# Fused cross-attention and sparse top-2 MoE block in raw Bass: pipelined attention and shared expert, on-chip routing lists, gathered expert pass

A Trainium2 kernel in raw Bass, reviewed for correctness before it was run.

## The reference

~~~python
import numpy as np
import jax
import jax.numpy as jnp
def _softmax(x, axis=-1):
    return jax.nn.softmax(x, axis=axis)
def _gelu(x):
    return jax.nn.gelu(x, approximate=True)
def _silu(x):
    return jax.nn.silu(x)
def _sigmoid(x):
    return jax.nn.sigmoid(x)
def _layernorm(x, axis=-1, eps=1e-05):
    m = jnp.mean(x, axis=axis, keepdims=True)
    v = jnp.var(x, axis=axis, keepdims=True)
    return (x - m) / jnp.sqrt(v + eps)
def _scatter_add(tgt, idx, src, axis=0):
    return tgt.at[idx].add(src)
def _segment_sum(src, seg, n):
    return jax.ops.segment_sum(src, seg, n)
kernel_name = 'mk_xattn_ffn_d1_seqx_r4_84614f'
def setup_inputs(seed: int=0):
    np.random.seed(seed)
    _w = jnp.asarray
    def _rec_inputs():
        import jax
        import jax.numpy as jnp
        _rk = jax.random.key(seed)
        x = 7.22e-05 + 1 * jax.random.normal(jax.random.fold_in(_rk, 1), (8, 512, 512), jnp.float32)
        _lenS = 512 - jax.random.randint(jax.random.fold_in(_rk, 7), (8,), 0, max(1, 512 // 4) + 1, jnp.int32)
        _lenS2 = 64 - jax.random.randint(jax.random.fold_in(_rk, 8), (8,), 0, max(1, 64 // 4) + 1, jnp.int32)
        _ctx_512P = jax.random.normal(jax.random.fold_in(_rk, 11), (8, 16, 128), jnp.float32)
        _ctx_512c = jax.random.dirichlet(jax.random.fold_in(_rk, 511), 0.3 * jnp.ones((16,), jnp.float32), (8, 64))
        _ctx_512t = jnp.einsum('bsk,bkd->bsd', _ctx_512c, _ctx_512P)
        _ctx_512t = _ctx_512t * jax.lax.rsqrt(jnp.mean(jnp.square(_ctx_512t)) + 1e-12) * 0.953939
        ctx_512 = -0.000514642 + 1.00011 * (_ctx_512t + 0.3 * jax.random.normal(jax.random.fold_in(_rk, 611), (8, 64, 128), jnp.float32))
        return (x, ctx_512)
    x, ctx_512 = _rec_inputs()
    def _L0_xattn_setup():
        import jax, jax.numpy as jnp
        import numpy as np
        B, S, H, NH, L = (2, 512, 512, 16, 128)
        HD = H // NH
        key = jax.random.key(seed)
        k1, k2, k3, k4, k5 = jax.random.split(key, 5)
        scale = 0.02
        return {'q': jax.random.normal(k1, (B, S, H), dtype=jnp.float32), 'latent_kv': jax.random.normal(k2, (B, S, L), dtype=jnp.float32), 'Wq': jax.random.normal(k3, (H, H), dtype=jnp.float32) * scale, 'Wkv_expand': jax.random.normal(k4, (2 * H, L), dtype=jnp.float32) * scale, 'Wout': jax.random.normal(k5, (H, H), dtype=jnp.float32) * scale}
    _L0_xattn_all = _L0_xattn_setup()
    _L0_xattn_in = {k: v for k, v in _L0_xattn_all.items() if k in ('Wq', 'Wkv_expand', 'Wout')}
    del _L0_xattn_all
    def _L0_ffn_setup():
        import jax, jax.numpy as jnp
        import numpy as np
        H = 512
        E = 8
        K = 2
        I = 256
        NS = 1
        B, S = (2, 512)
        key = jax.random.key(seed)
        ks = jax.random.split(key, 12)
        std = 0.02
        return {'hidden_states': jax.random.normal(ks[0], (B, S, H), dtype=jnp.float32), 'router_w': jax.random.normal(ks[1], (E, H), dtype=jnp.float32) * std, 'wg': jax.random.normal(ks[2], (E, H, I), dtype=jnp.float32) * std, 'wu': jax.random.normal(ks[3], (E, H, I), dtype=jnp.float32) * std, 'wd': jax.random.normal(ks[4], (E, I, H), dtype=jnp.float32) * std, 'sg_w': jax.random.normal(ks[5], (H, I * NS), dtype=jnp.float32) * std, 'sg_b': jnp.zeros((I * NS,), dtype=jnp.float32), 'su_w': jax.random.normal(ks[6], (H, I * NS), dtype=jnp.float32) * std, 'su_b': jnp.zeros((I * NS,), dtype=jnp.float32), 'sd_w': jax.random.normal(ks[7], (I * NS, H), dtype=jnp.float32) * std, 'sd_b': jnp.zeros((H,), dtype=jnp.float32)}
    _L0_ffn_all = _L0_ffn_setup()
    _L0_ffn_in = {k: v for k, v in _L0_ffn_all.items() if k in ('router_w', 'wg', 'wu', 'wd', 'sg_w', 'sg_b', 'su_w', 'su_b', 'sd_w', 'sd_b')}
    del _L0_ffn_all
    return {'x': x, 'ctx_512': ctx_512, 'L0_xattn_Wq': _L0_xattn_in['Wq'], 'L0_xattn_Wkv_expand': _L0_xattn_in['Wkv_expand'], 'L0_xattn_Wout': _L0_xattn_in['Wout'], 'L0_ffn_router_w': _L0_ffn_in['router_w'], 'L0_ffn_wg': _L0_ffn_in['wg'], 'L0_ffn_wu': _L0_ffn_in['wu'], 'L0_ffn_wd': _L0_ffn_in['wd'], 'L0_ffn_sg_w': _L0_ffn_in['sg_w'], 'L0_ffn_sg_b': _L0_ffn_in['sg_b'], 'L0_ffn_su_w': _L0_ffn_in['su_w'], 'L0_ffn_su_b': _L0_ffn_in['su_b'], 'L0_ffn_sd_w': _L0_ffn_in['sd_w'], 'L0_ffn_sd_b': _L0_ffn_in['sd_b']}
def reference(x, ctx_512, L0_xattn_Wq, L0_xattn_Wkv_expand, L0_xattn_Wout, L0_ffn_router_w, L0_ffn_wg, L0_ffn_wu, L0_ffn_wd, L0_ffn_sg_w, L0_ffn_sg_b, L0_ffn_su_w, L0_ffn_su_b, L0_ffn_sd_w, L0_ffn_sd_b):
    import jax
    import jax.numpy as jnp
    def _L0_xattn_ref(q, latent_kv, Wq, Wkv_expand, Wout):
        import jax, jax.numpy as jnp
        import numpy as np
        B, S, H, NH, L = (2, 512, 512, 16, 128)
        HD = H // NH
        b, sq, _ = q.shape
        sk = latent_kv.shape[1]
        qp = q @ Wq.T
        kv = latent_kv @ Wkv_expand.T
        k, v = jnp.split(kv, 2, axis=-1)
        qh = qp.reshape(b, sq, NH, HD).transpose(0, 2, 1, 3)
        kh = k.reshape(b, sk, NH, HD).transpose(0, 2, 1, 3)
        vh = v.reshape(b, sk, NH, HD).transpose(0, 2, 1, 3)
        inv_sqrt_d = 1.0 / jnp.sqrt(jnp.float32(HD))
        scores = jnp.einsum('bhqd,bhkd->bhqk', qh, kh) * inv_sqrt_d
        causal = jnp.tril(jnp.ones((sq, sk), dtype=bool))
        scores = jnp.where(causal, scores, jnp.finfo(scores.dtype).min)
        attn = jax.nn.softmax(scores, axis=-1)
        out = jnp.einsum('bhqk,bhkd->bhqd', attn, vh)
        out = out.transpose(0, 2, 1, 3).reshape(b, sq, H)
        return out @ Wout.T
    def _L0_ffn_ref(hidden_states, router_w, wg, wu, wd, sg_w, sg_b, su_w, su_b, sd_w, sd_b):
        import jax, jax.numpy as jnp
        import numpy as np
        H = 512
        E = 8
        K = 2
        I = 256
        NS = 1
        B, S = (2, 512)
        x = hidden_states.reshape(-1, H)
        T = x.shape[0]
        logits = x @ router_w.T
        scores, top_idx = jax.lax.top_k(logits, K)
        comb = jnp.zeros((T, E), dtype=x.dtype).at[jnp.arange(T)[:, None], top_idx].set(scores)
        g = jnp.einsum('td,edi->eti', x, wg)
        u = jnp.einsum('td,edi->eti', x, wu)
        h = jax.nn.silu(g) * u
        y = jnp.einsum('eti,eid->etd', h, wd)
        moe_out = jnp.einsum('etd,te->td', y, comb)
        se = jax.nn.silu(x @ sg_w + sg_b) * (x @ su_w + su_b) @ sd_w + sd_b
        out = (moe_out + se).reshape(hidden_states.shape)
        return out
    x = x + _L0_xattn_ref(_layernorm(x, axis=-1), ctx_512, L0_xattn_Wq, L0_xattn_Wkv_expand, L0_xattn_Wout)
    x = x + _L0_ffn_ref(_layernorm(x, axis=-1), L0_ffn_router_w, L0_ffn_wg, L0_ffn_wu, L0_ffn_wd, L0_ffn_sg_w, L0_ffn_sg_b, L0_ffn_su_w, L0_ffn_su_b, L0_ffn_sd_w, L0_ffn_sd_b)
    return x
_drawn_inputs = setup_inputs
def setup_inputs(seed=0):
    import zlib
    import numpy as np
    out = dict(_drawn_inputs(seed))
    spreads = {'L0_ffn_sg_b': (0.0, 0.8), 'L0_ffn_su_b': (0.0, 0.8), 'L0_ffn_sd_b': (0.0, 0.1)}
    factors = {'L0_xattn_Wq': 23.894}
    for name, (base, spread) in spreads.items():
        noise = np.random.default_rng([zlib.crc32(name.encode()), seed]).standard_normal(out[name].shape)
        drawn = base * np.exp(spread * noise) if base else spread * noise
        out[name] = jnp.asarray(drawn.astype(out[name].dtype))
    for name, factor in factors.items():
        out[name] = (out[name] * factor).astype(out[name].dtype)
    return out
~~~

## The kernel

A first version; none has passed the check yet.

The kernel runs layer norm, causal cross-attention over a 64-key context, a second layer norm, the shared expert and the router as one software pipeline over 32 token tiles, with each engine working several tiles apart. It then builds dense per-expert token lists on chip: one-hot top-2 masks are ranked by a triangular matmul, and one-hot matmuls place token numbers and weights into 72 slots. A second pipeline gathers normalised tokens per slot, runs the selected expert, and adds the weighted result to the output by accumulating DMA. Scratch for routing and the late expert weights reuse buffers that attention has finished with.

~~~python
import concourse.bass as bass
from concourse import mybir
from contextlib import ExitStack
F32 = mybir.dt.float32
I32 = mybir.dt.int32
U32 = mybir.dt.uint32
ALU = mybir.AluOpType
ACT = mybir.ActivationFunctionType
AX = mybir.AxisListType
P = 128
B, S, H = 8, 512, 512
NH, HD = 16, 32
SK, L = 64, 128
E, I = 8, 256
C = H // P
CI = I // P
PAIRS = NH // 2
HPC = P // HD
TPB = S // P
T = B * S // P
TOKENS = T * P
SLOTS = 2 * T + E
VW = HD + 1
EPS = 1e-5
BIG = 3.4e38
FAR = 8192.0
SCALE = float(HD) ** -0.5
AHEAD = 3
GU = C * 2 * I
WE = GU + CI * H
EARLY = 5
def xattn_moe(nc, x, ctxT, wqT, wkT, wvT, woT, routerT, experts, shared, sh_b, sd_b, out):
    xn_dram = nc.dram_tensor("normed_tokens", [TOKENS, H], F32, kind="Internal").ap()
    stack = ExitStack()
    with stack:
        def sb(name, shape, dt=F32):
            return stack.enter_context(nc.sbuf_tensor(name, shape, dt))
        def sem(name):
            return stack.enter_context(nc.semaphore(name))
        w_exp = sb("w_exp", [P, E, WE])
        w_sh = sb("w_sh", [P, WE])
        w_q = sb("w_q", [P, C, H])
        w_o = sb("w_o", [P, C, H])
        w_r = sb("w_r", [P, C, E])
        k_size = B * C * HPC * SK
        k_flat = w_exp[:, :, :].rearrange("p e w -> p (e w)")[:, E * WE - k_size:]
        k_bd = k_flat.rearrange("p (b c h k) -> p b c h k", b=B, c=C, h=HPC)
        v_bd = sb("v_bd", [P, B, PAIRS, 2, VW])
        ident = sb("ident", [P, P])
        sh_bias = sb("sh_bias", [P, 2 * I])
        sd_bias = sb("sd_bias", [P, H])
        mask = sb("mask", [P, SK])
        minus_half = sb("minus_half", [P, 1])
        ones_row = sb("ones_row", [1, P])
        x_in = sb("x_in", [P, 4, H])
        xn1 = sb("xn1", [P, H])
        xn1T = sb("xn1T", [P, C, P])
        qT = sb("qT", [P, C, P])
        probs = sb("probs", [P, NH, SK])
        probsT = sb("probsT", [P, PAIRS, P])
        attn = sb("attn", [P, NH, HD])
        attnT = sb("attnT", [P, C, P])
        x1 = sb("x1", [P, H])
        x1b = sb("x1b", [P, 2, H])
        xn2 = sb("xn2", [P, 2, H])
        xn2T = sb("xn2T", [P, C, P])
        gate_up = sb("gate_up", [P, 2 * I])
        tanh_g = sb("tanh_g", [P, I])
        hid = sb("hid", [P, I])
        hidT = sb("hidT", [P, CI, P])
        base = sb("base", [P, 2, H])
        stats = sb("stats", [P, 2, 6])
        moments = sb("moments", [P, 2, 2])
        rstd = sb("rstd", [P, 2, 2])
        recip = sb("recip", [P, NH])
        head_max = sb("head_max", [P, NH])
        logits = sb("logits", [P, T, E])
        gather_at = sb("gather_at", [P, SLOTS], U32)
        add_at = sb("add_at", [P, SLOTS], U32)
        weight_at = sb("weight_at", [P, SLOTS])
        expert_of = sb("expert_of", [1, SLOTS], I32)
        gather_now = sb("gather_now", [P, 4], U32)
        add_now = sb("add_now", [P, 2], U32)
        v_flat = v_bd[:, :, :, :, :].rearrange("p b r h w -> p (b r h w)")
        TE = T * E
        def scratch(n):
            return v_flat[:, n * TE:(n + 1) * TE]
        (eq, oneh1, oneh2, second, both, totals, ones_te, cum, before, rank_all, selected,
         steps128, rev) = [scratch(n) for n in range(13)]
        te = dict(t=T, e=E)
        small = sb("small", [P, 8 * T])
        picked = sb("picked", [P, 6, 2, T])
        picked_i = sb("picked_i", [P, 2, 2, T], I32)
        tri = xn1[:, 0:P]
        ones_pp = xn1[:, P:2 * P]
        iota_p = xn1[:, 2 * P:3 * P]
        iota_s = xn1[:, 3 * P:3 * P + SLOTS]
        token_no = small[:, 0:T]
        hot_lo = probs[:, :, :].rearrange("p h k -> p (h k)")[:, 0:4 * P].rearrange("p (n q) -> p n q", n=4)
        hot_hi = probsT[:, :, :].rearrange("p r q -> p (r q)")[:, 0:8 * SLOTS].rearrange(
            "p (n v s) -> p n v s", n=4, v=2)
        le_tab = x_in[0:1, :, :].rearrange("p a h -> p (a h)")[:, 0:SLOTS * E].rearrange("p (s e) -> p s e", e=E)
        y = base
        silu_g = tanh_g
        ctx_sb = x_in[:, 0:2, :].rearrange("p a h -> p (a h)").rearrange("p (b d k) -> p b d k", b=B, d=2)
        wk_sb = x_in[:, 2, :]
        wv_sb = x_in[:, 3, :]
        bias_rows = base[0:1, :, :]
        psum = stack.enter_context(nc.psum_tensor("psum", [P, 8, 512], F32))
        def bank(n, k=1):
            return psum[:, n:n + k, :].rearrange("p n w -> p (n w)")
        ctx_in = sem("ctx_in")
        wq_in, wo_in, wsh_in, experts_in, experts_late_in = [sem(n) for n in (
            "wq_in", "wo_in", "wsh_in", "experts_in", "experts_late_in")]
        const_made, const_ready, kv_zeroed = sem("const_made"), sem("const_ready"), sem("kv_zeroed")
        k_mm, bias_mm, v_mm, bias_copied, kv_copied, v_copied = [sem(n) for n in (
            "k_mm", "bias_mm", "v_mm", "bias_copied", "kv_copied", "v_copied")]
        x_loaded = [sem(f"x_loaded{i}") for i in range(4)]
        ln1_chain, ln1_var, ln1_rstd, ln2_chain, ln2_var, ln2_rstd, ln1_eps, ln2_eps = [sem(n) for n in (
            "ln1_chain", "ln1_var", "ln1_rstd", "ln2_chain", "ln2_var", "ln2_rstd", "ln1_eps", "ln2_eps")]
        xn1_ready, xn1T_mm, xn1T_ready, q_mm, qT_ready = [sem(n) for n in (
            "xn1_ready", "xn1T_mm", "xn1T_ready", "q_mm", "qT_ready")]
        scores_mm, masked, max_ready, shifted, probs_ready = [sem(n) for n in (
            "scores_mm", "masked", "max_ready", "shifted", "probs_ready")]
        probsT_mm, probsT_ready, av_mm, recip_ready, attn_ready = [sem(n) for n in (
            "probsT_mm", "probsT_ready", "av_mm", "recip_ready", "attn_ready")]
        attnT_mm, attnT_ready, proj_mm, x1_ready, x1b_ready = [sem(n) for n in (
            "attnT_mm", "attnT_ready", "proj_mm", "x1_ready", "x1b_ready")]
        xn2_ready, xn2T_mm, xn2T_ready, gu_mm, gu_ready, tanh_ready = [sem(n) for n in (
            "xn2_ready", "xn2T_mm", "xn2T_ready", "gu_mm", "gu_ready", "tanh_ready")]
        hid_chain, hid_ready, hidT_mm, hidT_ready, down_mm, base_ready = [sem(n) for n in (
            "hid_chain", "hid_ready", "hidT_mm", "hidT_ready", "down_mm", "base_ready")]
        xn2_stored = [sem(f"xn2_stored{i}") for i in range(2)]
        base_stored = [sem(f"base_stored{i}") for i in range(2)]
        route_const, route_chain, both_ready, rank_mm = [sem(n) for n in (
            "route_const", "route_chain", "both_ready", "rank_mm")]
        hot_ready, hot_used, list_mm, list_ready = [sem(n) for n in (
            "hot_ready", "hot_used", "list_mm", "list_ready")]
        gather_set, add_set = sem("gather_set"), sem("add_set")
        gathered = [sem(f"gathered{i}") for i in range(4)]
        xg_mm, xgT_ready, egu_mm, silu_ready, ehid_ready, ehidT_mm, ehidT_ready, edown_mm, y_ready, y_added = [
            sem(n) for n in ("xg_mm", "xgT_ready", "egu_mm", "silu_ready", "ehid_ready", "ehidT_mm",
                             "ehidT_ready", "edown_mm", "y_ready", "y_added")]
        def live(tile):
            return not isinstance(tile, int) or 0 <= tile < T
        def wait(eng, semaphore, value):
            if not isinstance(value, int) or value > 0:
                eng.wait_ge(semaphore, value)
        def over_tiles(eng, step, behind):
            for b in range(2):
                for j in range(TPB):
                    step(b, j)
            with eng.Fori(2, B) as b:
                for j in range(TPB):
                    step(b, j)
            for j in range(behind):
                step(B, j)
        def elive(tile):
            return not isinstance(tile, int) or 0 <= tile < SLOTS
        def over_list(eng, step, behind):
            for j in range(4):
                step(0, j)
            with eng.Fori(1, SLOTS // 4) as q:
                for j in range(4):
                    step(q, j)
            for j in range(behind):
                step(SLOTS // 4, j)
        block = stack.enter_context(nc.Block())
        @block.sync
        def _(sp):
            sp.dma_start(ctx_sb[:, :, 0, :], ctxT).then_inc(ctx_in, 16)
            sp.dma_start(ctx_sb[:, :, 1, :], ctxT).then_inc(ctx_in, 16)
            sp.dma_start(wk_sb, wkT).then_inc(ctx_in, 16)
            sp.dma_start(wv_sb, wvT).then_inc(ctx_in, 16)
            sp.dma_start(bias_rows[:, 0, :], sh_b).then_inc(ctx_in, 16)
            sp.dma_start(bias_rows[:, 1, :], sd_b).then_inc(ctx_in, 16)
            sp.dma_start(w_q[:, :, :], wqT).then_inc(wq_in, 16)
            sp.dma_start(w_r[:, :, :], routerT).then_inc(wq_in, 16)
            sp.wait_ge(v_mm, B)
            def step(b, j):
                tile = TPB * b + j
                wait(sp, x1_ready, tile - 3)
                sp.dma_start(x_in[:, j, :], x[bass.ds(tile * P, P), :]).then_inc(x_loaded[j], 16)
            def weights(b, j):
                if b == 0 and j == 1:
                    sp.dma_start(w_o[:, :, :], woT).then_inc(wo_in, 16)
                    sp.dma_start(w_sh[:, :], shared).then_inc(wsh_in, 16)
                if b == 1 and j == 0:
                    for e in range(EARLY):
                        sp.dma_start(w_exp[:, e, :], experts[:, e, :]).then_inc(experts_in, 16)
            for b in range(2):
                for j in range(TPB):
                    step(b, j)
                    weights(b, j)
            with sp.Fori(2, B) as b:
                for j in range(TPB):
                    step(b, j)
            sp.wait_ge(scores_mm, T)
            for e in range(EARLY, E):
                sp.dma_start(w_exp[:, e, :], experts[:, e, :]).then_inc(experts_late_in, 16)
        @block.gpsimd
        def _(pool):
            pool.memset(ident[:, :], 0.0).then_inc(const_made, 1)
            pool.memset(mask[:, :], BIG).then_inc(const_made, 1)
            pool.memset(minus_half[:, :], -0.5).then_inc(const_made, 1)
            pool.memset(ones_row[:, :], 1.0).then_inc(const_ready, 1)
            pool.wait_ge(const_made, 3)
            pool.affine_select(out=ident[:, :], in_=ident[:, :], compare_op=ALU.not_equal, fill=1.0, base=0,
                               pattern=[[-1, P]], channel_multiplier=1).then_inc(const_ready, 1)
            pool.affine_select(out=mask[:, :], in_=mask[:, :], compare_op=ALU.is_ge, fill=-BIG, base=0,
                               pattern=[[-1, SK]], channel_multiplier=1).then_inc(const_ready, 1)
            pool.memset(k_flat, 0.0).then_inc(kv_zeroed, 1)
            def inv_std(which, tile, var, eps_added, out_sem):
                pool.wait_ge(var, tile + 1)
                pool.tensor_scalar(rstd[:, which, 0:1], moments[:, which, 1:2], EPS, None, ALU.add).then_inc(eps_added, 1)
                pool.wait_ge(eps_added, tile + 1)
                pool.tensor_tensor(rstd[:, which, 1:2], rstd[:, which, 0:1], minus_half[:, :],
                                   ALU.pow).then_inc(out_sem, 1)
            pool.wait_ge(bias_copied, 2)
            def step(b, j):
                tile = TPB * b + j
                t3 = tile - 3
                if live(t3):
                    inv_std(1, t3, ln2_var, ln2_eps, ln2_rstd)
                if live(tile):
                    inv_std(0, tile, ln1_var, ln1_eps, ln1_rstd)
                if live(t3):
                    pool.wait_ge(x1_ready, t3 + 1)
                    wait(pool, base_ready, t3 - 1)
                    pool.tensor_tensor(x1b[:, (j - 3) % 2, :], x1[:, :], sd_bias[:, :], ALU.add).then_inc(x1b_ready, 1)
            over_tiles(pool, step, 3)
            pool.wait_ge(av_mm, T)
            pool.wait_ge(xn1T_mm, T)
            pool.memset(tri, 1.0).then_inc(route_const, 1)
            pool.memset(ones_pp, 1.0).then_inc(route_const, 1)
            pool.wait_ge(route_const, 1)
            pool.affine_select(out=tri, in_=tri, compare_op=ALU.is_ge, fill=0.0, base=-1,
                               pattern=[[1, P]], channel_multiplier=-1).then_inc(route_const, 1)
            pool.iota(iota_p, pattern=[[1, P]], base=0, channel_multiplier=0,
                      allow_small_or_imprecise_dtypes=True).then_inc(route_const, 1)
            pool.iota(iota_s, pattern=[[1, SLOTS]], base=0, channel_multiplier=0,
                      allow_small_or_imprecise_dtypes=True).then_inc(route_const, 1)
            pool.iota(token_no, pattern=[[P, T]], base=1, channel_multiplier=1,
                      allow_small_or_imprecise_dtypes=True).then_inc(route_const, 1)
            pool.iota(rev.rearrange("p (t e) -> p t e", **te), pattern=[[0, T], [-1, E]], base=E, channel_multiplier=0,
                      allow_small_or_imprecise_dtypes=True).then_inc(route_const, 1)
            pool.iota(steps128.rearrange("p (e t) -> p e t", **te), pattern=[[0, E], [P, T]], base=0,
                      channel_multiplier=0, allow_small_or_imprecise_dtypes=True).then_inc(route_const, 1)
            pool.wait_ge(list_ready, 1)
            for i in range(2):
                pool.wait_ge(xn2_stored[i], 16 * T // 2)
                pool.wait_ge(base_stored[i], 16 * T // 2)
            def gather(tile, ring):
                wait(pool, xg_mm, tile - 3)
                pool.tensor_copy(gather_now[:, ring:ring + 1], gather_at[:, bass.ds(tile, 1)]).then_inc(gather_set, 1)
                pool.wait_ge(gather_set, tile + 1)
                pool.indirect_dma_start(x_in[:, ring, :], None, xn_dram,
                                        bass.IndirectOffsetOnAxis(gather_now[:, ring:ring + 1], 0)).then_inc(gathered[ring], 16)
            def add(tile, ring):
                pool.tensor_copy(add_now[:, ring:ring + 1], add_at[:, bass.ds(tile, 1)]).then_inc(add_set, 1)
                pool.wait_ge(add_set, tile + 1)
                pool.wait_ge(y_ready, tile + 1)
                wait(pool, y_added, 16 * tile)
                pool.indirect_dma_start(out, bass.IndirectOffsetOnAxis(add_now[:, ring:ring + 1], 0),
                                        y[:, ring, :], None, bounds_check=TOKENS - 1, oob_is_err=False,
                                        compute_op=ALU.add).then_inc(y_added, 16)
            for t in range(8):
                gather(t, t % 4)
                if t >= 6:
                    add(t - 6, t % 2)
            with pool.Fori(2, SLOTS // 4) as q:
                for j in range(4):
                    gather(4 * q + j, j)
                    add(4 * q + (j - 6), j % 2)
            for t in range(SLOTS, SLOTS + 6):
                add(t - 6, t % 2)
            pool.wait_ge(y_added, 16 * SLOTS)
        @block.scalar
        def _(act):
            act.wait_ge(bias_mm, 2)
            act.activation(sh_bias[:, :], bank(4), ACT.Copy).then_inc(bias_copied, 1)
            act.activation(sd_bias[:, :], bank(5), ACT.Copy).then_inc(bias_copied, 1)
            def step(b, j):
                tile = TPB * b + j
                t2, t3, t4 = tile - 2, tile - 3, tile - 4
                if live(t2):
                    act.wait_ge(probsT_mm, t2 + 1)
                    act.activation(probsT[:, :, :], bank(2, 2), ACT.Copy).then_inc(probsT_ready, 1)
                if live(t3):
                    act.wait_ge(xn2T_mm, t3 + 1)
                    act.activation(xn2T[:, :, :], bank(4), ACT.Copy).then_inc(xn2T_ready, 1)
                    act.wait_ge(xn2_ready, t3 + 1)
                    act.dma_start(xn_dram[bass.ds(t3 * P, P), :], xn2[:, (j - 3) % 2, :]
                                  ).then_inc(xn2_stored[(j - 3) % 2], 16)
                if live(tile):
                    act.wait_ge(xn1T_mm, tile + 1)
                    act.activation(xn1T[:, :, :], bank(5), ACT.Copy).then_inc(xn1T_ready, 1)
                if live(tile - 1):
                    act.wait_ge(shifted, tile)
                    act.activation(probs[:, :, :], probs[:, :, :], ACT.Exp, scale=SCALE).then_inc(probs_ready, 1)
                if live(t4):
                    act.wait_ge(base_ready, t4 + 1)
                    act.dma_start(out[bass.ds(t4 * P, P), :], base[:, j % 2, :]).then_inc(base_stored[j % 2], 16)
                if live(t3):
                    act.wait_ge(gu_ready, t3 + 1)
                    act.activation(tanh_g[:, :], gate_up[:, 0:I], ACT.Tanh, scale=0.5).then_inc(tanh_ready, 1)
                if live(t2):
                    act.wait_ge(attnT_mm, t2 + 1)
                    act.activation(attnT[:, :, :], bank(6), ACT.Copy).then_inc(attnT_ready, 1)
                if live(tile):
                    act.wait_ge(q_mm, tile + 1)
                    act.activation(qT[:, :, :], bank(7), ACT.Copy).then_inc(qT_ready, 1)
                if live(t3):
                    act.wait_ge(hidT_mm, t3 + 1)
                    act.activation(hidT[:, :, :], psum[:, 3, 0:I], ACT.Copy).then_inc(hidT_ready, 1)
                    act.activation(logits[:, bass.ds(t3, 1), :], psum[:, 3, I:I + E], ACT.Copy).then_inc(hidT_ready, 1)
            over_tiles(act, step, 4)
            def estep(q, j):
                t = 4 * q + j
                if elive(t - 1):
                    act.wait_ge(egu_mm, t)
                    act.activation(silu_g[:, :], psum[:, 1, 0:I], ACT.Silu).then_inc(silu_ready, 1)
                if elive(t):
                    act.wait_ge(xg_mm, t + 1)
                    act.activation(xn2T[:, :, :], bank(0), ACT.Copy).then_inc(xgT_ready, 1)
                if elive(t - 1):
                    act.wait_ge(ehidT_mm, t)
                    act.activation(hidT[:, :, :], psum[:, 2, 0:I], ACT.Copy).then_inc(ehidT_ready, 1)
            over_list(act, estep, 1)
        @block.vector
        def _(dve):
            dve.memset(v_bd[:, :, :, :, :], 0.0).then_inc(kv_zeroed, 1)
            dve.wait_ge(kv_zeroed, 2)
            dve.memset(v_bd[0:SK, :, :, 0, HD:VW], 1.0).then_inc(kv_copied, 1)
            dve.memset(v_bd[SK:P, :, :, 1, HD:VW], 1.0).then_inc(kv_copied, 1)
            dve.wait_ge(k_mm, 1)
            for c in range(C):
                for h in range(HPC):
                    rows = slice(HD * h, HD * h + HD)
                    dve.tensor_copy(k_bd[rows, :, c, h, :],
                                    psum[rows, c, :].rearrange("p (b k) -> p b k", b=B)).then_inc(kv_copied, 1)
            for b in range(B):
                dve.wait_ge(v_mm, b + 1)
                for h in range(2):
                    rows = slice(SK * h, SK * h + SK)
                    dve.tensor_copy(v_bd[rows, b, :, h, 0:HD], psum[rows, 6 + b % 2, :].rearrange(
                        "p (r h d) -> p r h d", h=2, d=HD)[:, :, h, :]).then_inc(v_copied, 1)
            def stage_stats(which, src, chain, var, tile):
                dve.bn_stats(stats[:, which, :], src).then_inc(chain, 1)
                dve.wait_ge(chain, tile + 1)
                dve.bn_aggr(moments[:, which, :], stats[:, which, :]).then_inc(var, 1)
            def step(b, j):
                tile = TPB * b + j
                t1, t2, t3, t4 = tile - 1, tile - 2, tile - 3, tile - 4
                if live(t3):
                    dve.wait_ge(proj_mm, t3 + 1)
                    wait(dve, x1b_ready, t3)
                    dve.tensor_tensor(x1[:, :], bank(2), x_in[:, (j - 3) % 4, :], ALU.add).then_inc(x1_ready, 1)
                    dve.wait_ge(x1_ready, t3 + 1)
                    stage_stats(1, x1[:, :], ln2_chain, ln2_var, t3)
                if live(tile):
                    dve.wait_ge(x_loaded[j], 16 * (b + 1))
                    stage_stats(0, x_in[:, j, :], ln1_chain, ln1_var, tile)
                if live(t3):
                    uses = (TPB // 2) * b + (j - 3) // 2
                    wait(dve, xn2_stored[(j - 3) % 2], 16 * uses)
                    dve.wait_ge(ln2_rstd, t3 + 1)
                    dve.tensor_scalar(xn2[:, (j - 3) % 2, :], x1[:, :], moments[:, 1, 0:1], rstd[:, 1, 1:2],
                                      ALU.subtract, ALU.mult).then_inc(xn2_ready, 1)
                if live(tile):
                    dve.wait_ge(ln1_rstd, tile + 1)
                    wait(dve, xn1T_mm, tile)
                    dve.tensor_scalar(xn1[:, :], x_in[:, j, :], moments[:, 0, 0:1], rstd[:, 0, 1:2],
                                      ALU.subtract, ALU.mult).then_inc(xn1_ready, 1)
                if live(t4):
                    dve.wait_ge(down_mm, t4 + 1)
                    dve.wait_ge(x1b_ready, t4 + 1)
                    uses = (TPB // 2) * (b - 1) + j // 2
                    wait(dve, base_stored[j % 2], 16 * uses)
                    dve.tensor_tensor(base[:, j % 2, :], bank(5), x1b[:, j % 2, :], ALU.add).then_inc(base_ready, 1)
                if live(t1):
                    dve.wait_ge(scores_mm, t1 + 1)
                    wait(dve, probsT_mm, t1)
                    scores = bank(0, 2).rearrange("p (h k) -> p h k", k=SK)
                    if (j - 1) % TPB == 0:
                        dve.tensor_tensor(probs[:, :, :], scores, mask[:, None, :].to_broadcast([P, NH, SK]),
                                          ALU.min).then_inc(masked, 1)
                        dve.wait_ge(masked, b + 1)
                        scores = probs[:, :, :]
                    dve.tensor_reduce(head_max[:, :], scores, AX.X, ALU.max).then_inc(max_ready, 1)
                    dve.wait_ge(max_ready, t1 + 1)
                    dve.tensor_tensor(probs[:, :, :], scores, head_max[:, :, None].to_broadcast([P, NH, SK]),
                                      ALU.subtract).then_inc(shifted, 1)
                if live(t2):
                    dve.wait_ge(av_mm, t2 + 1)
                    av = psum[:, 6:8, 0:4 * 2 * VW].rearrange("p n (q w) -> p n q w", w=VW)
                    dve.reciprocal(recip[:, :].rearrange("p (n q) -> p n q", n=2), av[:, :, :, HD]).then_inc(recip_ready, 1)
                    dve.wait_ge(recip_ready, t2 + 1)
                    wait(dve, attnT_mm, t2)
                    dve.tensor_tensor(attn[:, :, :].rearrange("p (n q) d -> p n q d", n=2), av[:, :, :, 0:HD],
                                      recip[:, :].rearrange("p (n q) -> p n q", n=2)[:, :, :, None].to_broadcast(
                                          [P, 2, NH // 2, HD]), ALU.mult).then_inc(attn_ready, 1)
                if live(t3):
                    dve.wait_ge(gu_mm, t3 + 1)
                    dve.tensor_tensor(gate_up[:, :], bank(4), sh_bias[:, :], ALU.add).then_inc(gu_ready, 1)
                    dve.wait_ge(tanh_ready, t3 + 1)
                    dve.scalar_tensor_tensor(tanh_g[:, :], tanh_g[:, :], 1.0, gate_up[:, 0:I],
                                             ALU.add, ALU.mult).then_inc(hid_chain, 1)
                    dve.wait_ge(hid_chain, t3 + 1)
                    wait(dve, hidT_mm, t3)
                    dve.scalar_tensor_tensor(hid[:, :], tanh_g[:, :], 0.5, gate_up[:, I:2 * I],
                                             ALU.mult, ALU.mult).then_inc(hid_ready, 1)
            dve.wait_ge(bias_copied, 2)
            dve.wait_ge(const_ready, 3)
            over_tiles(dve, step, 4)
            links = [0]
            def link(ins):
                links[0] += 1
                ins.then_inc(route_chain, 1)
                dve.wait_ge(route_chain, links[0])
            def by_te(a):
                return a.rearrange("p (t e) -> p t e", **te)
            def by_et(a):
                return a.rearrange("p (e t) -> p e t", **te)
            def over_e(a):
                return a[:, :, None].to_broadcast([P, T, E])
            dve.wait_ge(hidT_ready, 2 * T)
            dve.wait_ge(route_const, 8)
            lg = logits[:, :, :]
            best = picked[:, 0, :, :]
            top = small[:, 2 * T:3 * T]
            def pick(values, k, oneh):
                link(dve.tensor_reduce(best[:, k, :], values, AX.X, ALU.max))
                link(dve.tensor_tensor(by_te(eq), values, over_e(best[:, k, :]), ALU.is_equal))
                link(dve.tensor_tensor(eq, eq, rev, ALU.mult))
                link(dve.tensor_reduce(top, by_te(eq), AX.X, ALU.max))
                link(dve.tensor_tensor(by_te(oneh), by_te(eq), over_e(top), ALU.is_equal))
            pick(lg, 0, oneh1)
            link(dve.scalar_tensor_tensor(second, oneh1, -BIG, logits[:, :, :].rearrange("p t e -> p (t e)"),
                                          ALU.mult, ALU.add))
            pick(by_te(second), 1, oneh2)
            dve.tensor_tensor(both, oneh1, oneh2, ALU.add).then_inc(both_ready, 1)
            link(dve.memset(ones_te, 1.0))
            link(dve.memset(by_et(ones_te)[:, :, 0:1], 0.0))
            dve.wait_ge(rank_mm, 1)
            rank = psum[:, 0, 0:TE]
            link(dve.tensor_copy(by_et(totals), by_te(psum[:, 0, TE:2 * TE]).rearrange("p t e -> p e t")))
            link(dve.tensor_tensor_scan(cum, ones_te, totals, 0.0, ALU.mult, ALU.add))
            link(dve.tensor_tensor(before, cum, totals, ALU.subtract))
            link(dve.tensor_tensor(by_te(rank_all), by_te(rank), by_et(before).rearrange("p e t -> p t e"), ALU.add))
            n_tiles, t_cum, t_before, ones_e = [small[:, 3 * T + 8 * n:3 * T + 8 * n + E] for n in range(4)]
            link(dve.tensor_tensor(by_et(eq), by_et(cum)[:, :, T - 1:T].to_broadcast([P, E, T]), by_et(steps128), ALU.is_gt))
            link(dve.tensor_reduce(n_tiles, by_et(eq), AX.X, ALU.add))
            link(dve.memset(ones_e, 1.0))
            link(dve.tensor_tensor_scan(t_cum, ones_e, n_tiles, 0.0, ALU.mult, ALU.add))
            link(dve.tensor_tensor(t_before, t_cum, n_tiles, ALU.subtract))
            link(dve.tensor_tensor(le_tab, t_cum[0:1, None, :].to_broadcast([1, SLOTS, E]),
                                   iota_s[0:1, :, None].to_broadcast([1, SLOTS, E]), ALU.is_le))
            exp_f = small[0:1, 4 * T:4 * T + SLOTS]
            link(dve.tensor_reduce(exp_f, le_tab, AX.X, ALU.add))
            link(dve.tensor_scalar(expert_of[:, :], exp_f, float(E - 1), None, ALU.min))
            within, first, lo, hi = [picked[:, n, :, :] for n in (1, 2, 3, 4)]
            for k, oneh in enumerate((oneh1, oneh2)):
                link(dve.tensor_tensor(selected, oneh, rank_all, ALU.mult))
                link(dve.tensor_reduce(within[:, k, :], by_te(selected), AX.X, ALU.add))
                link(dve.tensor_tensor(by_te(selected), by_te(oneh), t_before[:, None, :].to_broadcast([P, T, E]), ALU.mult))
                link(dve.tensor_reduce(first[:, k, :], by_te(selected), AX.X, ALU.add))
            link(dve.tensor_copy(picked_i[:, 0, :, :], within))
            link(dve.tensor_scalar(picked_i[:, 1, :, :], picked_i[:, 0, :, :], P - 1, None, ALU.bitwise_and))
            link(dve.tensor_copy(lo, picked_i[:, 1, :, :]))
            link(dve.tensor_scalar(picked_i[:, 1, :, :], picked_i[:, 0, :, :], 7, None, ALU.arith_shift_right))
            link(dve.tensor_copy(hi, picked_i[:, 1, :, :]))
            link(dve.tensor_tensor(hi, hi, first, ALU.add))
            def hot(t, k, n):
                col = bass.ds(t, 1)
                dve.tensor_scalar(hot_lo[:, n, :], iota_p, lo[:, k, col], None, ALU.is_equal)
                dve.tensor_scalar(hot_hi[:, n, 0, :], iota_s, hi[:, k, col], token_no[:, col], ALU.is_equal, ALU.mult)
                dve.tensor_scalar(hot_hi[:, n, 1, :], iota_s, hi[:, k, col], best[:, k, col],
                                  ALU.is_equal, ALU.mult).then_inc(hot_ready, 1)
            for t in range(2):
                for k in range(2):
                    hot(t, k, 2 * t + k)
            with dve.Fori(1, T // 2) as pair:
                for i in range(2):
                    for k in range(2):
                        dve.wait_ge(hot_used, 4 * pair + (2 * i + k - 3))
                        hot(2 * pair + i, k, 2 * i + k)
            dve.wait_ge(list_mm, 1)
            token1 = psum[:, 1, 0:SLOTS]
            fl = [hid[:, n * SLOTS:(n + 1) * SLOTS] for n in range(3)]
            link(dve.tensor_copy(weight_at[:, :], psum[:, 1, SLOTS:2 * SLOTS]))
            link(dve.tensor_scalar(fl[0], token1, 1.0, 0.0, ALU.subtract, ALU.max))
            link(dve.tensor_copy(gather_at[:, :], fl[0]))
            link(dve.tensor_scalar(fl[1], token1, 0.0, FAR, ALU.is_equal, ALU.mult))
            link(dve.tensor_tensor(fl[2], fl[1], fl[0], ALU.add))
            dve.tensor_copy(add_at[:, :], fl[2]).then_inc(list_ready, 1)
            def estep(q, j):
                t = 4 * q + j
                if elive(t - 1):
                    dve.wait_ge(silu_ready, t)
                    wait(dve, ehidT_mm, t - 1)
                    dve.tensor_tensor(hid[:, :], psum[:, 1, I:2 * I], silu_g[:, :], ALU.mult).then_inc(ehid_ready, 1)
                if elive(t - 2):
                    dve.wait_ge(edown_mm, t - 1)
                    wait(dve, y_added, 16 * (t - 3))
                    dve.tensor_scalar(y[:, j % 2, :], bank(3), weight_at[:, bass.ds(t - 2, 1)], None,
                                      ALU.mult).then_inc(y_ready, 1)
            dve.wait_ge(list_ready, 1)
            for i in range(2):
                dve.wait_ge(base_stored[i], 16 * T // 2)
            over_list(dve, estep, 2)
        @block.tensor
        def _(pe):
            pe.wait_ge(ctx_in, 6 * 16)
            pe.wait_ge(const_ready, 3)
            for c in range(C):
                last = pe.matmul(psum[:, c, :].rearrange("p (b k) -> p b k", b=B), wk_sb[:, c * P:(c + 1) * P],
                                 ctx_sb[:, :, 0, :], start=True, stop=True)
            last.then_inc(k_mm, 1)
            for n in range(2):
                pe.matmul(bank(4 + n), ones_row[:, :], bias_rows[:, n, :], start=True, stop=True).then_inc(bias_mm, 1)
            for b in range(B):
                wait(pe, v_copied, 2 * (b - 1))
                pe.matmul(bank(6 + b % 2), ctx_sb[:, b, :, :].rearrange("p d k -> p (d k)"), wv_sb,
                          start=True, stop=True).then_inc(v_mm, 1)
            def transposes(dst, src, n, done):
                for c in range(n):
                    last = pe.transpose(dst[:, c * P:(c + 1) * P], src[:, c * P:(c + 1) * P], ident[:, :])
                last.then_inc(done, 1)
            def product(dst, lhsT, rhs, n, done):
                for c in range(n):
                    last = pe.matmul(dst, lhsT[:, c, :], rhs[c], start=(c == 0), stop=(c == n - 1))
                if done is not None:
                    last.then_inc(done, 1)
            w_gu = [w_sh[:, c * 2 * I:(c + 1) * 2 * I] for c in range(C)]
            w_down = [w_sh[:, GU + c * H:GU + (c + 1) * H] for c in range(CI)]
            def step(b, j):
                tile = TPB * b + j
                t1, t2, t3 = tile - 1, tile - 2, tile - 3
                if live(t2):
                    pe.wait_ge(probs_ready, t2 + 1)
                    wait(pe, x1_ready, t3 + 1)
                    wait(pe, hidT_ready, 2 * (t3))
                    transposes(bank(2, 2), probs[:, :, :].rearrange("p h k -> p (h k)"), PAIRS, probsT_mm)
                if live(t1):
                    pe.wait_ge(qT_ready, t1 + 1)
                    wait(pe, shifted, t1)
                    if isinstance(t1, int) and t1 == 0:
                        pe.wait_ge(kv_copied, 2 + C * HPC)
                    batch = b + (j - 1) // TPB
                    for c in range(C):
                        last = pe.matmul(psum[:, c // 2, (c % 2) * 2 * P:(c % 2) * 2 * P + 2 * P], qT[:, c, :],
                                         k_bd[:, bass.ds(batch, 1), c, :, :].rearrange("p o h k -> p (o h k)"),
                                         start=True, stop=True)
                    last.then_inc(scores_mm, 1)
                if live(t3):
                    pe.wait_ge(xn2_ready, t3 + 1)
                    wait(pe, gu_ready, t3)
                    transposes(bank(4), xn2[:, (j - 3) % 2, :], C, xn2T_mm)
                if live(t2):
                    pe.wait_ge(probsT_ready, t2 + 1)
                    wait(pe, attnT_ready, t2)
                    wait(pe, qT_ready, t1 + 1 if live(t1) else T)
                    if isinstance(t2, int) and t2 == 0:
                        pe.wait_ge(v_copied, 2 * B)
                    batch = b + (j - 2) // TPB
                    for r in range(PAIRS):
                        col = (r % 4) * 2 * VW
                        last = pe.matmul(psum[:, 6 + r // 4, col:col + 2 * VW], probsT[:, r, :],
                                         v_bd[:, bass.ds(batch, 1), r, :, :].rearrange("p o h w -> p (o h w)"),
                                         start=True, stop=True)
                    last.then_inc(av_mm, 1)
                if live(tile):
                    pe.wait_ge(xn1_ready, tile + 1)
                    wait(pe, base_ready, tile - 3)
                    transposes(bank(5), xn1[:, :], C, xn1T_mm)
                if live(t3):
                    pe.wait_ge(xn2T_ready, t3 + 1)
                    if isinstance(t3, int) and t3 == 0:
                        pe.wait_ge(wsh_in, 16)
                    product(bank(4), xn2T, w_gu, C, gu_mm)
                if live(t2):
                    pe.wait_ge(attn_ready, t2 + 1)
                    transposes(bank(6), attn[:, :, :].rearrange("p h d -> p (h d)"), C, attnT_mm)
                if live(tile):
                    pe.wait_ge(xn1T_ready, tile + 1)
                    if isinstance(tile, int) and tile == 0:
                        pe.wait_ge(wq_in, 2 * 16)
                    for o in range(C):
                        for c in range(C):
                            last = pe.matmul(psum[:, 7, o * P:(o + 1) * P], w_q[:, c, o * P:(o + 1) * P],
                                             xn1T[:, c, :], start=(c == 0), stop=(c == C - 1))
                    last.then_inc(q_mm, 1)
                if live(t3):
                    pe.wait_ge(hid_ready, t3 + 1)
                    wait(pe, probsT_ready, t2 + 1 if live(t2) else T)
                    product(psum[:, 3, I:I + E], xn2T, [w_r[:, c, :] for c in range(C)], C, None)
                    transposes(psum[:, 3, :], hid, CI, hidT_mm)
                if live(t2):
                    pe.wait_ge(attnT_ready, t2 + 1)
                    if isinstance(t2, int) and t2 == 0:
                        pe.wait_ge(wo_in, 16)
                    product(bank(2), attnT, [w_o[:, c, :] for c in range(C)], C, proj_mm)
                if live(t3):
                    pe.wait_ge(hidT_ready, 2 * t3 + 1)
                    wait(pe, xn1T_ready, tile + 1 if live(tile) else T)
                    product(bank(5), hidT, w_down, CI, down_mm)
            over_tiles(pe, step, 3)
            pe.wait_ge(both_ready, 1)
            pe.wait_ge(route_const, 3)
            pe.wait_ge(shifted, T)
            pe.matmul(psum[:, 0, 0:TE], tri, both, start=True, stop=True)
            pe.matmul(psum[:, 0, TE:2 * TE], ones_pp, both, start=True, stop=True).then_inc(rank_mm, 1)
            def place(t, k, n, **flags):
                pe.wait_ge(hot_ready, 2 * t + k + 1)
                return pe.matmul(psum[:, 1, 0:2 * SLOTS], hot_lo[:, n, :],
                                 hot_hi[:, n, :, :].rearrange("p v s -> p (v s)"), **flags).then_inc(hot_used, 1)
            for t in range(2):
                for k in range(2):
                    place(t, k, 2 * t + k, start=(t + k == 0), stop=False)
            with pe.Fori(1, T // 2 - 1) as pair:
                for i in range(2):
                    for k in range(2):
                        place(2 * pair + i, k, 2 * i + k, start=False, stop=False)
            for i in range(2):
                for k in range(2):
                    last = place(T - 2 + i, k, 2 * i + k, start=False, stop=(i + k == 2))
            def expert_weights(e, at, width):
                return w_exp[:, bass.ds(e, 1), at:at + width].rearrange("p o w -> p (o w)")
            def estep(q, j):
                t = 4 * q + j
                if elive(t - 1):
                    pe.wait_ge(xgT_ready, t)
                    wait(pe, ehid_ready, t - 1)
                    e = pe.value_load(expert_of[0:1, bass.ds(t - 1, 1)], min_val=0, max_val=E - 1)
                    product(bank(1), xn2T, [expert_weights(e, c * 2 * I, 2 * I) for c in range(C)], C, egu_mm)
                if elive(t):
                    pe.wait_ge(gathered[j], 16 * (q + 1))
                    wait(pe, xgT_ready, t)
                    transposes(bank(0), x_in[:, j, :], C, xg_mm)
                if elive(t - 2):
                    pe.wait_ge(ehidT_ready, t - 1)
                    wait(pe, y_ready, t - 2)
                    e = pe.value_load(expert_of[0:1, bass.ds(t - 2, 1)], min_val=0, max_val=E - 1)
                    product(bank(3), hidT, [expert_weights(e, GU + c * H, H) for c in range(CI)], CI, edown_mm)
                if elive(t - 1):
                    pe.wait_ge(ehid_ready, t)
                    wait(pe, ehidT_ready, t - 1)
                    transposes(bank(2), hid, CI, ehidT_mm)
            pe.wait_ge(list_ready, 1)
            pe.wait_ge(experts_in, EARLY * 16)
            pe.wait_ge(experts_late_in, (E - EARLY) * 16)
            over_list(pe, estep, 2)
def kernel(**inputs):
    import numpy as np
    import concourse.bacc as bacc
    from concourse.bass_utils import run_bass_kernel_spmd as run
    a = {n: np.asarray(v) for n, v in inputs.items()}
    def rows(w):
        return w.reshape(-1, P, w.shape[-1]).transpose(1, 0, 2)
    def ffn(wg, wu, wd):
        gu = np.concatenate([rows(wg), rows(wu)], axis=2)
        return np.concatenate([gu.reshape(P, -1), rows(wd).reshape(P, -1)], axis=1)
    wg, wu, wd = (a["L0_ffn_" + n] for n in ("wg", "wu", "wd"))
    wkv = a["L0_xattn_Wkv_expand"]
    arrays = {
        "x": a["x"].reshape(TOKENS, H),
        "ctxT": a["ctx_512"].transpose(2, 0, 1),
        "wqT": rows(a["L0_xattn_Wq"].T),
        "wkT": wkv[:H].T,
        "wvT": wkv[H:].T,
        "woT": rows(a["L0_xattn_Wout"].T),
        "routerT": rows(a["L0_ffn_router_w"].T),
        "experts": np.stack([ffn(wg[e], wu[e], wd[e]) for e in range(E)], axis=1),
        "shared": ffn(a["L0_ffn_sg_w"], a["L0_ffn_su_w"], a["L0_ffn_sd_w"]),
        "sh_b": np.concatenate([a["L0_ffn_sg_b"], a["L0_ffn_su_b"]]).reshape(1, 2 * I),
        "sd_b": a["L0_ffn_sd_b"].reshape(1, H),
    }
    arrays = {n: np.ascontiguousarray(v) for n, v in arrays.items()}
    nc = bacc.Bacc("TRN2", target_bir_lowering=False, num_devices=1)
    args = [nc.dram_tensor(n, v.shape, mybir.dt.from_np(v.dtype), kind="ExternalInput").ap() for n, v in arrays.items()]
    out = nc.dram_tensor("out", [TOKENS, H], F32, kind="ExternalOutput").ap()
    xattn_moe(nc, *args, out)
    r = run(nc, [arrays], core_ids=[0])
    return r.results[0]["out"].reshape(B, S, H)
~~~

## The check

The check is the build for the chip, then a run in the instruction-level simulator with its race detector on. The run must end, and the outputs must be finite and agree with the reference within bounds. The ways it can end:

A. it passes
B. a data race: two accesses to the same memory (SBUF, PSUM or DRAM) that nothing orders, a PSUM bank conflict among them
C. a semaphore race: a wait that different increments can meet, or an increment or clear that is not ordered with a wait and can change what the wait sees
D. deadlock or hang: instructions wait on each other for ever, whether the build finds the cycle, the simulator stops, or the run times out
E. NaN or inf turns up in an output or on the way
F. wrong values: finite, but they differ from the reference by more than the check allows
G. a read of memory that was never written or still holds another tile's data, or an access out of bounds
H. the build refuses the kernel: no space, an operand or instruction that the hardware rules do not allow, or a check of the builder such as low-precision accumulation
I. the chip stops the program with an error

## The review, before the run

**Space.** The SBUF tensors sum to about 203,000 bytes per partition. The Trainium skill's SBUF page leaves about 208 KiB, so they fit. `k_flat` starts at float 16384 of `w_exp`, and the `EARLY` experts end at 15360. Experts 5 to 7 load after `sp.wait_ge(scores_mm, T)`. Safe.

**Setup.** `ctx_in` gets six DMAs against a wait of 96. `kv_zeroed` gets one increment from Pool and one from Vector against 2. `kv_copied` reaches 2 + 16, which the first scores matmul awaits. Banks 6 and 7 alternate under `wait(pe, v_copied, 2 * (b - 1))`. `x_in` is reloaded only after `v_mm` reaches 8. Safe.

**Attention pipeline, PSUM.**
- Banks 0–1: `wait(pe, shifted, t1)`.
- Banks 2–3: `x1_ready` at t3+1, `hidT_ready` at 2*t3, then `probsT_ready`.
- Bank 4: `gu_ready`, then `xn2T_ready`.
- Bank 5: `base_ready` at tile-3, then `xn1T_ready`. In the tail, where no new xn1 transpose runs, `hid_ready` still follows the previous base on Vector.
- Banks 6–7: `attnT_ready`, `qT_ready`, `attn_ready`.

Every reuse is ordered. Several matmul groups share a bank, but each finishes before the next starts, so cleared written-bits do no harm.

**Pipeline, SBUF and progress.** The slot arithmetic holds: `uses` equals t3//2 and t4//2, and each store semaphore ends at 256. Same-engine read-after-write on Vector and Pool has its own wait (`ln1_chain`, `max_ready`, `recip_ready`, `hid_chain`, `eps_added`). Walking one step through all engines finds no cycle. The tails of 3 (PE, Pool) and 4 (ACT, Vector) drain every tile.

**Numerics.** The mask is needed only on the first tile of each batch, and `masked` counts b+1. Subtracting a maximum from -3.4e38 stays finite. SiLU through tanh is algebraically right. `(var+eps)` to the power -0.5 as a Pool `tensor_tensor` is the operand form least certain to be accepted by the build.

**Routing.** `route_const` gets eight increments against waits of 1, 3 and 8, all from Pool in order. `tri` keeps p < i, so ranks are exclusive. The `cum` scan resets per expert. Tile counts are ceilings, and their sum fits 72 slots. `hot_used` is awaited at m-3 for hot number m, which matches four ring slots. `hot_ready` is awaited at 2t+k+1. Both reach 64.

**List completion.** This place deserves the least trust. Vector then executes `dve.wait_ge(list_mm, 1)` before it reads `token1` and the weights from bank 1. The producer would be the last placement matmul. `place` attaches only `.then_inc(hot_used, 1)`. The final loop assigns `last = place(T - 2 + i, k, 2 * i + k, start=False, stop=(i + k == 2))` and never uses `last` again; the next line is `def expert_weights`. Across all five engine programs, `list_mm` appears only where it is created and in this wait. It gets zero increments against a wait for 1.

Vector therefore stops there for good and never issues the `add_at` copy that carries `list_ready`. Pool waits at `pool.wait_ge(list_ready, 1)` and PE at `pe.wait_ge(list_ready, 1)`. ACT enters `over_list` and blocks on `xg_mm`. Only SP can finish, after its last expert loads. No data path or input avoids the wait, because the code is straight-line.

**Could something fail sooner?** No race or unwritten read turned up in the attention phase or in routing before that wait. A build refusal is the main competitor: pow on Pool, register-offset operands, or the indirect accumulate. The gathered expert pass is never reached, so faults there cannot show first.

Chances: A 1%, B 3%, C 1%, D 88%, E 1%, F 1%, G 1%, H 4%, I 0%.

Forecast: D.

## The result

The version deadlocked.

~~~text
DeadlockException: Deadlock detected!
simulate(): machine quiescent with 22 timeline(s) still parked — deadlock:
  core 0 I-1698: parked on SemWait { wait: SyncWait { sync_type: semaphore, id: 169, ant_name: Some("list_mm"), wait_mode: sem_ge_imm, wait_value: Some(1), wait_reg: None }, receive_overhead_ns: 7 }
  core 0 I-1700: parked on DeviceAcquire { device: Engine { engine: DVE, component: WAIT_STAGE }, role: OTHER, parts: DeviceParts { mask: 65535, mode: 0 } }
  core 0 I-1702: parked on DeviceAcquire { device: Engine { engine: DVE, component: WAIT_STAGE }, role: OTHER, parts: DeviceParts { mask: 65535, mode: 0 } }
  core 0 I-1704: parked on DeviceAcquire { device: Engine { engine: DVE, component: WAIT_STAGE }, role: OTHER, parts: DeviceParts { mask: 65535, mode: 0 } }
  core 0 I-1706: parked on DeviceAcquire { device: Engine { engine: DVE, component: WAIT_STAGE }, role: OTHER, parts: DeviceParts { mask: 65535, mode: 0 } }
  core 0 I-1708: parked on DeviceAcquire { device: Engine { engine: DVE, component: WAIT_STAGE }, role: OTHER, parts: DeviceParts { mask: 65535, mode: 0 } }
  core 0 I-1711: parked on DeviceAcquire { device: Engine { engine: DVE, component: WAIT_STAGE }, role: OTHER, parts: DeviceParts { mask: 65535, mode: 0 } }
  core 0 I-3072: parked on SemWait { wait: SyncWait { sync_type: semaphore, id: 170, ant_name: Some("list_ready"), wait_mode: sem_ge_imm, wait_value: Some(1), wait_reg: None }, receive_overhead_ns: 12 }
  core 0 I-321: parked on SemWait { wait: SyncWait { sync_type: semaphore, id: 170, ant_name: Some("list_ready"), wait_mode: sem_ge_imm, wait_value: Some(1), wait_reg: None }, receive_overhead_ns: 8 }
  core 0 I-3732: parked on SemWait { wait: SyncWait { sync_type: semaphore, id: 97, ant_name: Some("barrier_Pool_Activation_PE_DVE_SP_release"), wait_mode: sem_ge_imm, wait_value: Some(1), wait_reg: None }, receive_overhead_ns: 0 }
  core 0 I-3886: parked on DeviceAcquire { device: Engine { engine: Activation, component: WAIT_STAGE }, role: OTHER, parts: DeviceParts { mask: 65535, mode: 0 } }
  core 0 I-881: parked on SemWait { wait: SyncWait { sync_type: semaphore, id: 177, ant_name: Some("xg_mm"), wait_mode: sem_ge_imm, wait_value: Some(1), wait_reg: None }, receive_overhead_ns: 8 }
  core 0 I-883: parked on DeviceAcquire { device: Engine { engine: Activation, component: WAIT_STAGE }, role: OTHER, parts: DeviceParts { mask: 65535, mode: 0 } }
  core 0 I-885: parked on DeviceAcquire { device: Engine { engine: Activation, component: WAIT_STAGE }, role: OTHER, parts: DeviceParts { mask: 65535, mode: 0 } }
[cut]
~~~

## The repair

A later version passed the same check. Against the failing version:

~~~diff
--- before.py
+++ after.py
@@ -110,6 +110,7 @@
         def bank(n, k=1):
             return psum[:, n:n + k, :].rearrange("p n w -> p (n w)")
         ctx_in = sem("ctx_in")
+        waits_met = sem("waits_met")
         wq_in, wo_in, wsh_in, experts_in, experts_late_in = [sem(n) for n in (
             "wq_in", "wo_in", "wsh_in", "experts_in", "experts_late_in")]
         const_made, const_ready, kv_zeroed = sem("const_made"), sem("const_ready"), sem("kv_zeroed")
@@ -134,8 +135,8 @@
         base_stored = [sem(f"base_stored{i}") for i in range(2)]
         route_const, route_chain, both_ready, rank_mm = [sem(n) for n in (
             "route_const", "route_chain", "both_ready", "rank_mm")]
-        hot_ready, hot_used, list_mm, list_ready = [sem(n) for n in (
-            "hot_ready", "hot_used", "list_mm", "list_ready")]
+        hot_ready, hot_used, list_ready = [sem(n) for n in (
+            "hot_ready", "hot_used", "list_ready")]
         gather_set, add_set = sem("gather_set"), sem("add_set")
         gathered = [sem(f"gathered{i}") for i in range(4)]
         xg_mm, xgT_ready, egu_mm, silu_ready, ehid_ready, ehidT_mm, ehidT_ready, edown_mm, y_ready, y_added = [
@@ -146,6 +147,8 @@
         def wait(eng, semaphore, value):
             if not isinstance(value, int) or value > 0:
                 eng.wait_ge(semaphore, value)
+        def plain(eng):
+            eng.sem_inc(waits_met, 1)
         def over_tiles(eng, step, behind):
             for b in range(2):
                 for j in range(TPB):
@@ -212,6 +215,7 @@
             pool.memset(k_flat, 0.0).then_inc(kv_zeroed, 1)
             def inv_std(which, tile, var, eps_added, out_sem):
                 pool.wait_ge(var, tile + 1)
+                plain(pool)
                 pool.tensor_scalar(rstd[:, which, 0:1], moments[:, which, 1:2], EPS, None, ALU.add).then_inc(eps_added, 1)
                 pool.wait_ge(eps_added, tile + 1)
                 pool.tensor_tensor(rstd[:, which, 1:2], rstd[:, which, 0:1], minus_half[:, :],
@@ -254,6 +258,7 @@
                 wait(pool, xg_mm, tile - 3)
                 pool.tensor_copy(gather_now[:, ring:ring + 1], gather_at[:, bass.ds(tile, 1)]).then_inc(gather_set, 1)
                 pool.wait_ge(gather_set, tile + 1)
+                plain(pool)
                 pool.indirect_dma_start(x_in[:, ring, :], None, xn_dram,
                                         bass.IndirectOffsetOnAxis(gather_now[:, ring:ring + 1], 0)).then_inc(gathered[ring], 16)
             def add(tile, ring):
@@ -261,6 +266,7 @@
                 pool.wait_ge(add_set, tile + 1)
                 pool.wait_ge(y_ready, tile + 1)
                 wait(pool, y_added, 16 * tile)
+                plain(pool)
                 pool.indirect_dma_start(out, bass.IndirectOffsetOnAxis(add_now[:, ring:ring + 1], 0),
                                         y[:, ring, :], None, bounds_check=TOKENS - 1, oob_is_err=False,
                                         compute_op=ALU.add).then_inc(y_added, 16)
@@ -348,6 +354,7 @@
             def stage_stats(which, src, chain, var, tile):
                 dve.bn_stats(stats[:, which, :], src).then_inc(chain, 1)
                 dve.wait_ge(chain, tile + 1)
+                plain(dve)
                 dve.bn_aggr(moments[:, which, :], stats[:, which, :]).then_inc(var, 1)
             def step(b, j):
                 tile = TPB * b + j
@@ -485,7 +492,7 @@
                     for k in range(2):
                         dve.wait_ge(hot_used, 4 * pair + (2 * i + k - 3))
                         hot(2 * pair + i, k, 2 * i + k)
-            dve.wait_ge(list_mm, 1)
+            dve.wait_ge(hot_used, 2 * T)
             token1 = psum[:, 1, 0:SLOTS]
             fl = [hid[:, n * SLOTS:(n + 1) * SLOTS] for n in range(3)]
             link(dve.tensor_copy(weight_at[:, :], psum[:, 1, SLOTS:2 * SLOTS]))
@@ -624,7 +631,7 @@
                         place(2 * pair + i, k, 2 * i + k, start=False, stop=False)
             for i in range(2):
                 for k in range(2):
-                    last = place(T - 2 + i, k, 2 * i + k, start=False, stop=(i + k == 2))
+                    place(T - 2 + i, k, 2 * i + k, start=False, stop=(i + k == 2))
             def expert_weights(e, at, width):
                 return w_exp[:, bass.ds(e, 1), at:at + width].rearrange("p o w -> p (o w)")
             def estep(q, j):
@@ -632,6 +639,7 @@
                 if elive(t - 1):
                     pe.wait_ge(xgT_ready, t)
                     wait(pe, ehid_ready, t - 1)
+                    plain(pe)
                     e = pe.value_load(expert_of[0:1, bass.ds(t - 1, 1)], min_val=0, max_val=E - 1)
                     product(bank(1), xn2T, [expert_weights(e, c * 2 * I, 2 * I) for c in range(C)], C, egu_mm)
                 if elive(t):
@@ -641,6 +649,7 @@
                 if elive(t - 2):
                     pe.wait_ge(ehidT_ready, t - 1)
                     wait(pe, y_ready, t - 2)
+                    plain(pe)
                     e = pe.value_load(expert_of[0:1, bass.ds(t - 2, 1)], min_val=0, max_val=E - 1)
                     product(bank(3), hidT, [expert_weights(e, GU + c * H, H) for c in range(CI)], CI, edown_mm)
                 if elive(t - 1):
~~~

## Which parts matter

Each of these was run through the same check:

- only the part of the repair at lines 113 to 113 (from `wq_in, wo_in, wsh_in, experts_in, experts_late_in = [sem(n) for n in (`) of the failing version: deadlocked, as before
- only the part of the repair at lines 488 to 627 (from `dve.wait_ge(list_mm, 1)`) of the failing version: passed the check

## Why

**Fault.** Before reading the placement result from PSUM bank 1, the Vector program executes `dve.wait_ge(list_mm, 1)`. Nothing increments that semaphore. In the printed code `list_mm` occurs only where it is created and in this wait.

On the TensorE side, `place` ends in `.then_inc(hot_used, 1)`. The final loop stores its result as `last = place(T - 2 + i, k, 2 * i + k, start=False, stop=(i + k == 2))` and does nothing with `last`.

**Order of events.** This is a missing producer, not a cycle.

- Vector finishes its one-hot loop and stops at the `list_mm` wait. The log shows I-1698 parked on `list_mm` with `wait_value: Some(1)`. Six more instructions in the printed part are parked on the wait stage of engine DVE, which fits instructions queued behind it.
- Later in Vector's own code stands `dve.tensor_copy(add_at[:, :], fl[2]).then_inc(list_ready, 1)`, the only source of `list_ready`. It is never reached.
- TensorE has already issued all its placements when it comes to `pe.wait_ge(list_ready, 1)`, so nothing in its code after that wait could release Vector from the `list_mm` wait. Pool stops at `pool.wait_ge(list_ready, 1)`, before its first gather. I-3072 and I-321 are parked on `list_ready`. The log does not name their engines, but Vector's own later wait on it is out of reach, so these two are Pool and TensorE.
- ScalarE has entered `over_list`, and its first wait is for `xg_mm` to reach 1. That increment comes from TensorE's transposes after TensorE's `list_ready` wait. I-881 is parked there.
- One instruction waits for a barrier release. That fits SyncE at the end of its program, though the log does not name the engine.

**The cure.** The repair replaces the wait with `dve.wait_ge(hot_used, 2 * T)`. With T = 32 the target is 64. TensorE calls `place` 4 times in the prologue, 4 times in each of the 14 trips of `pe.Fori(1, T // 2 - 1)`, and 4 times at the end: 4 + 56 + 4 = 64.

Vector's highest earlier wait on `hot_used` is 4·15 + 0 = 60, so 64 is a new and stricter point. Each increment belongs to one placement matmul, so 64 can be met only when every one has completed. Vector's reads of bank 1 are therefore ordered after the whole accumulation. This cures the fault and supplies the ordering that the old wait was meant to give.

**Which lines matter.** The part at lines 488 to 627 passed alone. It holds the new wait and the removal of the unused `last =`; that removal changes no instruction, so the wait is what cures.

The part at line 113, which adds `waits_met`, deadlocked as before. The `plain(...)` calls were absent from the passing part, so the check does not need them. Deleting `list_mm` from the semaphore list was absent too, and is only tidying.

**Not settled.** The runs do not show what the `plain` increments are for, or whether they matter outside this check. Putting an increment of `list_mm` on the last placement matmul in place of its `hot_used` increment would follow the same reasoning, but was not run.

## On a chip

Yes: Vector would wait for ever on a semaphore that nothing increments (assuming it starts at 0), the engines that need the lists would stop behind it, and the execute would time out. This rests on the code and on the Trainium skill's page "Debugging Trainium Hangs", which gives unsatisfiable semaphore waits as one cause of kernel hangs; no chip run is shown.

## The review in hindsight

The review was right and named the exact line. The deciding step was to look for the producer of the semaphore as well as its waiter: "Across all five engine programs, `list_mm` appears only where it is created and in this wait." It paired that with the unused `last` in TensorE's final loop and with `.then_inc(hot_used, 1)` as the only increment in `place`.

It then followed the stall outward: Pool and TensorE on `list_ready`, ScalarE on `xg_mm`, SyncE alone able to finish. The parked waits agree, so far as the printed log goes. It also noted that the wait lies in straight-line code, so no data could avoid it.

Its main competitor, a build refusal over pow on Pool, register-offset operands or the indirect accumulate, is closed by the runs. The failing version reached the simulator, and the part with the new wait passed with those instructions unchanged. No real flaw shows. The review left the gathered expert pass untraced, but said that faults there could not show first, which holds for the run though not for a refusal at the build.

## What to carry to other kernels

In hand-synchronised code, list every semaphore with its increments and its waits, and treat a wait that is reached, asks for more than the semaphore's starting value and has no increment anywhere as a hang. A result kept in a variable such as `last` and never used can be a sign that an intended `then_inc` was left out. When each of N producer instructions already increments one semaphore by 1 on its own completion, and nothing else increments or clears it, waiting for the full count N, here 64, can replace a separate "finished" semaphore; count N over the prologue, every loop trip and the epilogue.
